# A change to a kernel

A Trainium2 kernel in raw Bass. Each change is traced through the code before it is run; then its result is given, and at the end why.

## The inputs

From the reference program:

~~~python
kernel_name = 'mk_metaformer_d2_conv_nchw256_r2_0f2673'
~~~

The reference program's inputs, by name, type and shape:

~~~text
x: float32 [2, 128, 48, 48]
L0_conv_qkv_w: float32 [384]
L0_conv_qkv_b: float32 [384]
L0_conv_out_w: float32 [128, 128]
L0_conv_pos_table: float32 [225, 8]
L0_ffn_router_w: float32 [8, 128]
L0_ffn_w1: float32 [8, 128, 128]
L0_ffn_b1: float32 [8, 128]
L0_ffn_w2: float32 [8, 128, 128]
L0_ffn_b2: float32 [8, 128]
L1_conv_W1: float32 [1, 1, 9, 1, 1]
L1_conv_W2: float32 [32, 1, 9, 9]
L1_conv_conv1_w: float32 [32, 128]
L1_conv_conv1_b: float32 [32]
L1_conv_conv2_w: float32 [128, 32]
L1_conv_conv2_b: float32 [128]
L1_conv_gn1_g: float32 [32]
L1_conv_gn1_b: float32 [32]
L1_conv_gnm_g: float32 [32]
L1_conv_gnm_b: float32 [32]
L1_conv_gn2_g: float32 [128]
L1_conv_gn2_b: float32 [128]
L1_ffn_gate_w: float32 [128, 16]
L1_ffn_gate_b: float32 [16]
L1_ffn_w1: float32 [16, 128, 256]
L1_ffn_w2: float32 [16, 128, 256]
L1_ffn_w3: float32 [16, 256, 128]
~~~

## The kernel

This version passes the check below. Parts that the changes do not touch are left out, as marked.

~~~python
import concourse.bass as bass
# ... lines 2 to 8 stand in the diff
    ACT = mybir.ActivationFunctionType
    AX = mybir.AxisListType.X
    ds = bass.ds
    P = 128
    NB = 2
    IMG = 48
    NT = IMG * IMG
    TT = NT // P
    HEADS, HD, WS, WK = 8, 16, 4, 8
    NW = IMG // WS
    HW_ = NW // 2
    STEPS = 2 * NW
    Q = WS * WS
    KEYS = WK * WK
    GRID = NW + 1
    GROW = GRID * Q
    TG = 3
    NG = TT // TG
    EX = (8, 16)
    RING = 4
    GW = 1
    BITS = 4
    J = -(-((2 * NT + (P - 1) * EX[1]) // P) // RING) * RING
    WORDS = J // RING
    EMAX = max(EX)
    DG = TG * P
# ... lines 35 to 40 stand in the diff
    KX, KA = 9, 3
    names = {}
    ctx = ExitStack()
    with ctx:
        def sb(name, shape, dt=fp32):
            return ctx.enter_context(nc.sbuf_tensor(name, shape, dt))
        def S(name):
            if name not in names:
# ... lines 49 to 62 stand in the diff
        VT = [big[:, o + k * W:o + (k + 1) * W].rearrange("p (n c) -> p n c", c=P) for k in range(4)]
        o += 4 * W
        QBD = [big[:, o + k * W:o + (k + 1) * W].rearrange("p (w m) -> p w m", m=P // 2) for k in range(4)]
        W12 = big[:, 0:EX[1] * 512].rearrange("p (e h) -> p e h", h=512)
        W3 = sb("w3", [P, EX[1], 2, P])
        n = EX[0] * P
        moe0 = sb("moe0_or_conv1", [P, 2 * n])
        W1E, W2E = (moe0[:, k * n:(k + 1) * n].rearrange("p (e c) -> p e c", c=P) for k in range(2))
        B1C = sb("moe0_b1", [P, EX[0]])
        B2D = sb("moe0_b2", [ROWS, DG])
        CM = [sb(f"chan_major{b}", [P, NT]) for b in range(NB)]
        o = 2 * HALF
# ... lines 75 to 81 stand in the diff
        att2 = sb("att2_or_moe", [P, 14 * P])
        PTB = gath[:, 8 * W:12 * W]
# ... lines 84 to 90 stand in the diff
        o += 38 + 224
# ... lines 92 to 97 stand in the diff
        BIAS = sb("pos_bias", [P, KEYS])
        OWT = sb("out_w", [P, P])
        OWP = sb("out_w_parity", [P, 2, P])
# ... lines 101 to 107 left out
        GB = sb("gate_b", [P, EX[1]])
# ... lines 109 to 113 left out
        RT = sb("route", [P, 6, EMAX * TT])
        RS = sb("route_small", [P, 8, EMAX])
        RV = sb("route_rows", [P, 4, TT])
        RV4 = sb("route_packed", [P, J // RING])
        EJ = sb("expert_cmp", [P, EMAX * J // 2])
        EPK = [sb(f"experts_of_tiles{b}", [P, WORDS], i32) for b in range(NB)]
# ... lines 120 to 125 stand in the diff
            views = [att2[:, o + k * width:o + (k + 1) * width] for k in range(n)]
            o += n * width
            return views
        XTS, SG, HID = carve(2, P), carve(2, 256), carve(4, 256)
        W12S = [CM[0][:, k * 512:(k + 1) * 512].rearrange("p (a c) -> p a c", c=P) for k in range(RING)]
        XTS += [CM[0][:, RING * 512 + k * P:RING * 512 + (k + 1) * P] for k in range(2)]
        o = 0
        CMT = [a.rearrange("p (g n) -> p g n", n=P) for a in carve(NB, NG * P)]
# ... lines 134 to 143 stand in the diff
            return a[:, :].rearrange("p (r w h q) -> p r w h q", w=HW_, h=2, q=Q)[:, wy, :, hf, :]
        def attend(step, n):
            def at(k):
                b, s = divmod(n - k, STEPS)
                return (n - k, b, s // 2) if 0 <= b < NB else None
            step(n % 2, at)
# ... lines 150 to 156 left out
        def normed(*ln):
# ... lines 158 to 170 left out
        half, shared = DN // 2, NB * STEPS
# ... lines 172 to 185 left out
            *every(2, 4, groups("AN", "LR", 0, 0)), (19, ("LG", 0, 1)), (20, ("RC", 0, 1, 0)), (21, ("RE", 0, 1)), *every(22, 1, choice(0, 1, 1, 6)),
# ... lines 187 to 190 left out
            *every(56, 2, groups("AN", "XL", 0)), (61, ("XC", 0)), (62, ("XCE", 0)), (62, ("GN", "XC", 0)), (65, ("GS", "XC", 0)), (67, ("GQ", "XC", 0)),
            (69, ("XCH", 0)), *every(71, 1, taps(0, 0, 54)), (89, ("GN", "XM", 0)), (91, ("GS", "XM", 0)), (93, ("GQ", "XM", 0)), (95, ("XMH", 0)),
            *every(96, 1, [("XU", 0, n) for n in range(4)])])
        order += [*normed("XL", 1), *[("XU", 0, n) for n in range(4, 8)], ("GN", "XU", 0), *groups("XG", 1), ("GS", "XU", 0), ("GQ", "XU", 0),
                  ("XC", 1), ("XCE", 1), ("GN", "XC", 1), ("GS", "XC", 1), ("GQ", "XC", 1), ("XCH", 1), *groups("XUH", 0),
                  *taps(1, 0, 9), *groups("XZ", 0), *groups("AN", "XL", 1), *taps(1, 9, 24), *routing(1, 0), *taps(1, 24, 54),
                  *choice(1, 0, 1, 6), ("GN", "XM", 1), ("GS", "XM", 1), ("RP", 0), ("GQ", "XM", 1), ("XMH", 1), ("RS", 0),
                  *[("XU", 1, n) for n in range(8)], ("GN", "XU", 1), ("GS", "XU", 1), ("GQ", "XU", 1), *groups("XUH", 1), *groups("XZ", 1),
# ... lines 199 to 217 left out
        def ln_wait(eng, *ph):
            k = on_act(*ph)
            eng.wait_ge(S("ln_done_act" if k else "ln_done_dve"), lt_of[k].index(ph) + 1)
        def ln_wait_all(eng, *ln):
            for k in (False, True):
                mine = [g for g in range(NG) if on_act(*ln, g) == k]
                if mine:
                    ln_wait(eng, *ln, mine[-1])
        def t_bank(n):
            return banks[t_banks[n]]
        def t_wait_full(eng, n):
            eng.wait_ge(S("t_full"), n + 1)
        def t_wait_read(eng, n):
            eng.wait_ge(S(f"t_read{t_banks[n]}"), t_turn[n] + 1)
        def t_wait_bank(eng, n):
            if t_turn[n]:
                eng.wait_ge(S(f"t_read{t_banks[n]}"), t_turn[n])
            if n >= behind_attention:
                eng.wait_ge(S("attn_y"), NB * NW)
        def t_wait_all_read(eng, *ph):
            last = [group_no[(*ph, g)] for g in range(NG)]
            for k in sorted({t_banks[n] for n in last}):
                t_wait_read(eng, max(n for n in last if t_banks[n] == k))
# ... lines 241 to 255 left out
        def gn_cols(ph):
            name, b = ph
# ... lines 258 to 268 stand in the diff
                    phases[name](*where)
        def tile_groups(eng, b, step, lag, experts=True):
            E = EX[1]
            words = EPK[b]
            held = eng.alloc_register(name=f"word_before_{eng.engine.name}{b}") if experts else None
            top = 2 ** (BITS * RING) - 1
            word = {}
            def group(q, h, w, first=False, last=False):
                word["before"] = eng.snap(held, min_val=0, max_val=top) if experts and not first else None
                def load():
                    if experts and not last:
                        word["now"] = eng.value_load(words[0:1, ds(w, 1)], min_val=0, max_val=top)
                for r in range(RING if not last else lag):
                    def expert(k):
                        slot = r - k
                        bits = word["now"] if slot >= 0 else word["before"]
                        shift = BITS * (slot % RING)
                        return (bits >> shift) & (E - 1) if shift else bits & (E - 1)
                    step(q * RING + r, r, h, expert, load)
                if experts and not last:
                    eng.reg_mov(held, word["now"])
            n = J // RING
            turns = (n - 2) // 2
            group(0, 0, 0, first=True)
            group(1, 1, 1)
            with eng.Fori(1, turns + 1) as turn:
                for h in range(2):
                    group(turn * 2 + h, h, turn * 2 + h)
            for q in range(2 * turns + 2, n):
                group(q, q % 2, q)
            group(n, n % 2, None, last=True)
        @block.sync
        def _(sp):
            for b in range(NB):
                sp.dma_start(XT[b][:, :, :], x_tok[b]).then_inc(S(f"x_in{b}"), 16)
                if b == 0:
                    sp.dma_start(CON[:, :], consts).then_inc(S("consts_in"), 16)
# ... lines 306 to 311 left out
            sp.dma_start(W1E[:, :, :], moe0_w1).then_inc(S("moe0_in"), 16)
            sp.dma_start(W2E[:, :, :], moe0_w2).then_inc(S("moe0_in"), 16)
            sp.dma_start(B1C[:, :], moe0_b1).then_inc(S("moe0_in"), 16)
            sp.dma_start(B2D[:, :], moe0_b2).then_inc(S("moe0_in"), 16)
            sp.dma_start(W3[:, :, :, :], moe1_w3).then_inc(S("moe1_in"), 16)
            def grid(b):
                return xv_dram[b].rearrange("(y x n) c -> y x n c", y=GRID, x=GRID)
# ... lines 319 to 325 stand in the diff
            def window_right(b):
                v = grid(b)
# ... lines 328 to 331 left out
            def window_bottom(b):
                sp.wait_ge(S(f"window_right{b}"), 16 * WS)
                rows = xv_dram[b].rearrange("(y x a f) c -> y x a (f c)", y=GRID, x=GRID, a=WS)
                sp.dma_start(rows[NW], rows[NW - 1][:, WS - 1:WS].broadcast_to([GRID, WS, WS * P])).then_inc(S(f"window_bottom{b}"), 16)
            def values(n):
# ... lines 337 to 344 left out
                for yb in range(2):
                    src = grid(b)[row + yb][hf:hf + NW].rearrange("(n w x) q c -> w (x q) n c", w=2, x=2)
                    for wl in range(2):
# ... lines 348 to 356 stand in the diff
                sp.dma_start(comb_dram[b][P:NG * ROWS, :], CMS[0:NG * ROWS - P, P:2 * P]).then_inc(S(f"comb_stored{b}"), 16)
                sp.wait_ge(S(f"comb_stored{b}"), 32)
                sp.dma_start(CMT[b][0:ROWS, :, :], comb_dram[b].rearrange("(g r) p -> r g p", r=ROWS)).then_inc(S(f"comb_rows{b}"), 16)
            def gates(k):
                b, q = divmod(k, 2 * NG)
                if k >= 3:
# ... lines 363 to 398 stand in the diff
                values(n)
                if n == 3:
# ... lines 401 to 408 left out
            sp.wait_ge(S("probs"), NB * STEPS)
            gates(0)
            sp.wait_ge(S("p_transposed"), NB * STEPS)
            gates(1)
            sp.wait_ge(S("weighed"), NB * STEPS)
            gates(2)
            sp.wait_ge(S("attn_y"), NB * NW)
            sp.wait_ge(S("scores"), NB * STEPS)
            for k in range(3, 4 * NG):
                gates(k)
                if k - 3 < EX[1] // 2:
                    e = 2 * (k - 3)
# ... lines 421 to 442 stand in the diff
                    nc.gpsimd.tensor_tensor(TOEP[:, a * KX:(a + 1) * KX, 32 * r:32 * r + 32], I32.unsqueeze(1).broadcast_to([P, KX, 32]),
                                            W2R[:, 4 * a - r + 3, :].unsqueeze(2).broadcast_to([P, KX, 32]), ALU.mult)
            nc.gpsimd.tensor_scalar(BAND[:, :], DJ[:, 0:32], W1C[:, 1:2], None, ALU.mult).then_inc(S("band"), 1)
            for j in range(1, 7):
                nc.gpsimd.tensor_scalar(BND[:, :], DJ[:, 32 * j:32 * j + 32], W1C[:, j + 1:j + 2], None, ALU.mult).then_inc(S("band"), 1)
                pool.wait_ge(S("band"), 2 * j)
                nc.gpsimd.tensor_tensor(BAND[:, :], BAND[:, :], BND[:, :], ALU.add).then_inc(S("band"), 1)
                pool.wait_ge(S("band"), 2 * j + 1)
            for r in range(4):
                blk = TOEP[32 * r:32 * r + 32, KX + KX // 2, 32 * r:32 * r + 32]
                nc.gpsimd.tensor_tensor(blk, blk, BAND[32 * r:32 * r + 32, :], ALU.add).then_inc(S("toeplitz"), 1)
                pool.wait_ge(S("toeplitz"), r + 1)
            def queries(n, b, row):
                if n % STEPS == 0:
                    pool.wait_ge(S("q_ready"), NG * (b + 1))
# ... lines 458 to 460 left out
                nc.gpsimd.tensor_tensor(out_, of_step(QY[b], row, n % 2).unsqueeze(2).broadcast_to([P, HW_, HEADS // 2, Q]),
                                        HM.unsqueeze(1).unsqueeze(3).broadcast_to([P, HW_, HEADS // 2, Q]),
                                        ALU.mult).then_inc(S("qbd"), 1)
            def shift(n):
# ... lines 465 to 467 left out
                nc.gpsimd.tensor_tensor(sb_, sb_, MXS[:, hf, :].unsqueeze(2).broadcast_to([P, HW_, KEYS]), ALU.subtract).then_inc(S("shifted"), 1)
            def norm(n):
# ... lines 470 to 475 left out
                nc.gpsimd.tensor_tensor(pn, pe_, RRC[:, hf, :].unsqueeze(2).broadcast_to([P, HW_, KEYS]), ALU.mult).then_inc(S("probs"), 1)
            def att(hf, at):
# ... lines 478 to 486 left out
            def add_normed(*ph):
                *ln, g = ph
                b, tiles = ln[-1], slice(g * TG, (g + 1) * TG)
                ln_wait(pool, *ph)
                nc.gpsimd.tensor_tensor(XT[b][:, tiles, :], XT[b][:, tiles, :], TN[b][:, tiles, :], ALU.add).then_inc(S(f"normed_added{b}"), 1)
            def dense(n):
                if n < DN:
# ... lines 494 to 497 left out
                    nc.gpsimd.tensor_tensor(HB[n % DRING], HB[n % DRING], GB_[k % 3][:, n % 4, :], ALU.mult).then_inc(S("gated"), 1)
            def pad(b):
                if b == 1:
                    pool.wait_ge(S("y_used"), DN)
# ... lines 502 to 525 stand in the diff
                hf = n % 2
                if n % STEPS == 0:
                    t_wait_all_read(pe, "LNA", b)
# ... lines 529 to 567 left out
            def att(hf, at):
# ... lines 569 to 597 left out
            def dense(n):
# ... lines 599 to 630 left out
            def route_b(b):
                E = EX[1]
# ... lines 633 to 635 left out
            def moe(b):
                if b == 0:
                    pe.wait_ge(S("moe1_in"), 16 * (1 + EX[1] // 2))
                    for k in range(NB):
                        t_wait_all_read(pe, "RT", 1, k)
                pe.wait_ge(S(f"experts{b}"), 1)
                def tx(j, r, h):
                    if r == 0:
                        pe.wait_ge(S(f"xs_in{h}"), (j - RING * h) * (16 // (2 * RING)) + 16 * (1 + b * through_buffer(h)))
                    if not isinstance(j, int) or b or j >= 2:
                        pe.wait_ge(S("xt_out"), j - 1 + b * J)
                    nc.tensor.transpose(banks[r % 2][:, 0:P], XS[h * RING + r], IDN).then_inc(S("x_transposed"), 1)
                def hid(j, r):
                    pe.wait_ge(S("xt_out"), j + 1 + b * J)
                    pe.wait_ge(S("w12_copied"), j + 1 + b * J)
                    if not isinstance(j, int) or b or j >= 2:
                        pe.wait_ge(S("hid1"), j - 1 + b * J)
                    for a in range(4):
                        ins = nc.tensor.matmul(banks[2 + r % 2][:, a * P:(a + 1) * P], W12S[r][:, a, :], XTS[r][:, :], start=True, stop=True)
                    ins.then_inc(S("h_full1"), 1)
                def ym(j, r, e):
                    if isinstance(j, int) and j == 0 and b == 0:
                        pe.wait_ge(S("routed1"), 1)
                    pe.wait_ge(S("hid1"), j + 1 + b * J)
                    if not isinstance(j, int) or b or j >= 2:
                        pe.wait_ge(S("y_ready"), j - 1 + b * J)
                    for a in range(2):
                        ins = nc.tensor.matmul(banks[6 + r % 2][:, 0:P], HID[r][:, a * P:(a + 1) * P], W3[:, ds(e, 1), a, :],
                                               start=(a == 0), stop=(a == 1))
                    ins.then_inc(S("y_full1"), 1)
                def step(j, r, h, expert, load):
                    ok = lambda k: not isinstance(j, int) or 0 <= j - k < J
                    if ok(0):
                        tx(j, r, h)
                    if ok(2):
                        hid(j - 2, (r + 2) % RING)
                    if r == 0:
                        load()
                    if ok(4):
                        ym(j - 4, r, expert(4))
                tile_groups(pe, b, step, 4)
# ... lines 677 to 682 left out
            def conv1(b):
# ... lines 684 to 709 left out
            def conv2(b, n):
# ... lines 711 to 723 left out
            run(LNA=lambda *w: normed_group(pe, "LNA", *w), A=lambda n: attend(att, n), YA=attended, RT=lambda *w: normed_group(pe, "RT", *w), LG=logits, RX=comb_rows,
                D=dense, RP=route_b, M=moe, XG=lambda *w: normed_group(pe, "XG", *w), XC=conv1, XT=taps, GS=group_stats, XU=conv2, XZ=conv_sum)
        @block.scalar
        def _(act):
# ... lines 728 to 743 left out
            def evac(dst, *ph):
                n, g = group_no[ph], ph[-1]
                t_wait_full(act, n)
                t_read(nc.scalar.activation(dst[:, g * TG * P:(g + 1) * TG * P], t_bank(n)[:, 0:TG * P], ACT.Copy), n)
            def lna(b, g):
# ... lines 749 to 755 left out
                nc.scalar.activation(QY[b][:, g * TG * P:(g + 1) * TG * P], src, ACT.Identity, bias=QS[:, 1:2], scale=QS[:, 0:1]).then_inc(S("q_ready"), 1)
# ... lines 757 to 773 left out
            def o_out(n, b, row):
# ... lines 775 to 778 left out
                nc.scalar.activation(OS[row % 2][:, :, hf].rearrange("p a w q -> p w a q"), banks[6 + hf][:, 0:192].rearrange("p (w a q) -> p w a q", a=2, q=Q),
                                     ACT.Identity, bias=VB, scale=VW).then_inc(S("o_out"), 1)
            def y_out(b, row):
                act.wait_ge(S("projected"), row + 1 + b * NW)
                nc.scalar.activation(QY[b][:, :].rearrange("p (r w h q) -> p r w h q", w=HW_, h=2, q=Q)[:, row].rearrange("p w h q -> p h w q"),
                                     banks[1][:, 0:NW * Q].rearrange("p (h w q) -> p h w q", h=2, q=Q), ACT.Copy).then_inc(S("attn_y"), 1)
            def att(hf, at):
# ... lines 786 to 793 left out
            def logit_exp(l, b):
# ... lines 795 to 798 left out
                nc.scalar.activation(RT[:, 1, 0:TT * EX[l]], RT[:, 0, 0:TT * EX[l]], ACT.Exp).then_inc(S("logit_exp"), 1)
            def dense(n):
                if n < DN:
                    act.wait_ge(S("h_full"), n + 1)
                    if n >= DRING:
                        act.wait_ge(S("y_used"), n - DRING + 1)
                    e = n % EX[0]
                    nc.scalar.activation(HB[n % DRING], banks[HBANK[n % 2]][:, 0:DG], ACT.Gelu, bias=B1C[:, e:e + 1]).then_inc(S("gelu"), 1)
            def moe(b):
                def xt(j, r):
                    act.wait_ge(S("x_transposed"), j + 1 + b * J)
                    if not isinstance(j, int) or b or j >= RING:
                        act.wait_ge(S("h_full1"), j + 1 - RING + b * J)
                    nc.scalar.activation(XTS[r][:, :], banks[r % 2][:, 0:P], ACT.Copy).then_inc(S("xt_out"), 1)
                def nonlin(j, r):
                    act.wait_ge(S("h_full1"), j + 1 + b * J)
# ... lines 815 to 833 stand in the diff
                nc.scalar.activation(gv[:, 6:7], gv[:, 5:6], ACT.Sqrt).then_inc(S("gn_std"), 1)
            def gn_coef(name, b):
                act.wait_ge(S("gn_coef"), gns.index((name, b)) + 1)
                return {"bias": GVB[b][:, 8:9], "scale": GVB[b][:, 7:8]}
            def conv1(b):
                act.wait_ge(S("conv1"), b + 1)
                if b == 1:
                    act.wait_ge(S("y_used"), DN)
                for hh in range(2):
                    nc.scalar.activation(HC[b][:, hh, :], banks[C1[b][hh]][:, 0:HALF], ACT.Identity, bias=C1B).then_inc(S("hc_ready"), 1)
            def conv_padded(b):
# ... lines 845 to 850 left out
            def conv_mid(b):
# ... lines 852 to 855 left out
            def conv2(b, n):
# ... lines 857 to 859 left out
                nc.scalar.activation(cm[:, hh * NW * NW // 2:(hh + 1) * NW * NW // 2, r, :],
                                     banks[UP[b][n % len(UP[b])]][:, 0:HALF].rearrange("p (n x) -> p n x", x=WS),
                                     ACT.Identity, bias=C2B).then_inc(S("up_out"), 1)
            def conv_out(b, g):
                norm = gn_coef("XU", b)
                cols = slice(g * DG, (g + 1) * DG)
                nc.scalar.activation(QY[b][:, cols], CM[b][:, cols], ACT.Relu, **norm).then_inc(S("z3_ready"), 1)
            def route_a(l, b, g):
                if l == 1:
                    act.wait_ge(S("z3_ready"), (b + 1) * NG)
# ... lines 870 to 876 stand in the diff
            def link(ins):
                chain[0] += 1
                ins.then_inc(S("dve_chain"), 1)
                dve.wait_ge(S("dve_chain"), chain[0])
            tt, ts = nc.vector.tensor_tensor, nc.vector.tensor_scalar
# ... lines 882 to 886 left out
            def layer_norm(*ph):
# ... lines 888 to 898 left out
                ts(lv[:, 3, :], lv[:, 3, :], 1.0 / P, eps, ALU.mult, ALU.add).then_inc(S("ln_var"), 1)
            def coefficients(*ph):
# ... lines 901 to 903 left out
                nc.vector.scalar_tensor_tensor(lv[:, 6, :], lv[:, 0, :], -1.0, lv[:, 5, :], ALU.mult, ALU.mult).then_inc(S("ln_coef"), 1)
# ... lines 905 to 912 left out
            def prepare():
                dve.wait_ge(S("consts_in"), 64)
                ts(QS[:, 0:1], QW, HD ** -0.5, None, ALU.mult)
                ts(QS[:, 1:2], QB, HD ** -0.5, None, ALU.mult).then_inc(S("q_scaled"), 1)
# ... lines 917 to 922 left out
            def keys(b, g):
                n = group_no[("LNA", b, g)]
                if b == 1:
                    t_wait_full(dve, n)
                    ts(QY[b][:, g * TG * P:(g + 1) * TG * P], t_bank(n)[:, 0:TG * P], QS[:, 0:1], QS[:, 1:2], ALU.mult, ALU.add).then_inc(S("q_ready"), 1)
                dve.wait_ge(S("q_ready"), b * NG + g + 1)
                t_read(ts(KG[b][:, 2 * g:2 * g + 2, 0:NW * Q], t_bank(n)[:, 0:TG * P].rearrange("p (v n) -> p v n", v=2), KW, KB, ALU.mult, ALU.add), n)
            def edges(k):
                t_wait_all_read(dve, "LNA", k)
                right = KG[k].rearrange("p y (x a e) -> p x y a e", a=WS, e=WS)
                link(nc.vector.tensor_copy(right[:, NW, 0:NW], right[:, NW - 1, 0:NW, :, WS - 1:WS].broadcast_to([P, NW, WS, WS])))
                rows = KG[k].rearrange("p y (x a e) -> p y a x e", a=WS, e=WS)
# ... lines 935 to 945 left out
            def sums(n):
                hf = n % 2
                dve.wait_ge(S("exps"), n + 1)
                nc.vector.tensor_reduce(RSM[:, hf, :], three(PE_[hf]), AX, ALU.add).then_inc(S("summed"), 1)
# ... lines 950 to 953 left out
            def att(hf, at):
# ... lines 955 to 958 left out
            def add_group(m, b, g):
                t_wait_full(dve, m)
                xt = XT[b][:, g * TG:(g + 1) * TG, :]
# ... lines 962 to 967 left out
            def route_views(l):
                E = EX[l]
                return (lambda k: RT[:, k, 0:TT * E].rearrange("p (t e) -> p t e", e=E), [RV[:, k, :] for k in range(4)],
                        lambda v: v.unsqueeze(2).broadcast_to([P, TT, E]), lambda v: v.unsqueeze(1).broadcast_to([P, TT, E]))
            def choose(l, b, piece):
# ... lines 973 to 975 left out
                if piece == 0:
# ... lines 977 to 982 left out
                    else:
# ... lines 984 to 986 left out
                        tt(row(0), row(0), over_e(v[0]), ALU.subtract).then_inc(S("logit_shift"), 1)
# ... lines 988 to 992 left out
                if piece in (2, 3):
# ... lines 994 to 999 left out
                    if k == 0:
                        link(nc.vector.scalar_tensor_tensor(row(1), row(2), -2.0, row(1), ALU.mult, ALU.add))
                if piece == 4:
                    if l:
                        tt(row(5), row(2), row(3), ALU.add).then_inc(S("chosen"), 1)
                    link(tt(v[2], v[0], v[1], ALU.add))
# ... lines 1006 to 1015 stand in the diff
                    parts = [RT[:, k, 0:c].rearrange("p (g t e) -> p g t e", e=E, t=TG) for k in range(2)]
                    tt(COMB[:, :, :, :].rearrange("p g e t -> p g t e"), parts[0], parts[1], ALU.add).then_inc(S("comb_set"), 1)
            def comb_rows(b):
# ... lines 1019 to 1025 left out
            def dense(n):
                if n >= DLAG and (n - DLAG) % EX[0] == EX[0] - 1:
                    added((n - DLAG) // EX[0])
            def added(gg):
                b, g = divmod(gg, NG)
                dve.wait_ge(S(f"normed_added{b}"), g + 1)
                dve.wait_ge(S("y_used"), EX[0] * (gg + 1))
                xt = XT[b][:, g * TG:(g + 1) * TG, :]
                tt(xt, xt, banks[YBANK[gg % 2]][:, 0:DG].rearrange("p (t c) -> p t c", c=P), ALU.add).then_inc(S("y_read"), 1)
# ... lines 1035 to 1040 left out
            def slots(b):
# ... lines 1042 to 1080 left out
                nc.vector.tensor_copy(EPK[b][:, :], RV4[:, 0:WORDS]).then_inc(S(f"experts{b}"), 1)
            def moe(b):
                def weights(j, r, e):
                    if not isinstance(j, int) or b or j >= RING:
                        dve.wait_ge(S("h_full1"), j + 1 - RING + b * J)
                    nc.vector.tensor_copy(W12S[r].rearrange("p a c -> p (a c)"),
                                          W12[:, ds(e, 1), :].rearrange("p a c -> p (a c)")).then_inc(S("w12_copied"), 1)
                def first(j, r):
                    dve.wait_ge(S("silu"), j + 1 + b * J)
# ... lines 1090 to 1101 stand in the diff
                    dve.wait_ge(S("moe1_in"), 16 * (1 + EX[1] // 2))
                dve.wait_ge(S(f"experts{b}"), 1)
# ... lines 1104 to 1118 stand in the diff
                    ins = nc.vector.bn_stats(GST[:, k, :], a)
                link(ins)
                link(nc.vector.bn_aggr(gv[:, 2:4], GST[:, 0:len(chunks), :]))
                ts(gv[:, 0:1], gv[:, 2:3], 1.0, None, ALU.mult)
                link(tt(gv[:, 4:5], gv[:, 2:3], gv[:, 2:3], ALU.mult))
                tt(gv[:, 1:2], gv[:, 4:5], gv[:, 3:4], ALU.add).then_inc(S("gn_in"), 1)
# ... lines 1125 to 1129 left out
                ts(gv[:, 5:6], gv[:, 5:6], 1e-5, None, ALU.add).then_inc(S("gn_var"), 1)
# ... lines 1131 to 1134 left out
                tt(gv[:, 8:9], beta, gv[:, 10:11], ALU.subtract).then_inc(S("gn_coef"), 1)
            def conv1(b):
                dve.wait_ge(S("hc_ready"), 2 * (b + 1))
                gn(("XC", b), [HC[b][:, hh, :] for hh in range(2)], N1G, N1B)
            def conv_mid(b):
                dve.wait_ge(S("conv2"), b + 1)
                dve.wait_ge(S("hp_ready"), b + 1)
                gn(("XM", b), [banks[TAP[b][hh]][:, 0:HALF] for hh in range(2)], NMG, NMB)
            def conv2(b):
# ... lines 1144 to 1146 left out
            def conv_sum(b, g):
                if g == 0:
                    dve.wait_ge(S(f"normed_added{b}"), 2 * NG)
                add_group(group_no[("XZ", b, g)], b, g)
                t_wait_read(dve, group_no[("XZ", b, g)])
# ... lines 1152 to 1156 left out
def constants():
    import numpy as np
    P, E, J, TT = 128, 16, 52, 18
    p = np.arange(P)
    j = np.arange(7)[:, None, None] + 1
    d = ((p[None, :, None] % 32) - np.arange(32)[None, None, :] + 4 == j)
    cols = [np.eye(P), p[:, None] < p[None, :], np.ones((P, P)),
            ((p[:, None] % 32) // 2 == (p[None, :] % 32) // 2) / 8.0, (p[:, None] // 8 == p[None, :] // 8) / 8.0,
# ... lines 1165 to 1171 stand in the diff
    import concourse.bacc as _bacc
    from concourse import mybir as _mybir
    from concourse.bass_utils import run_bass_kernel_spmd as _run
    a = {k: np.asarray(v) for k, v in inputs.items()}
    P = 128
    x = a["x"].reshape(2, P, 12, 4, 12, 4).transpose(0, 2, 4, 3, 5, 1).reshape(2, 18, P, P).transpose(0, 2, 1, 3)
# ... lines 1178 to 1186 left out
    w2_rows = np.zeros((4, 32, 12, 9), np.float32)
    for r in range(4):
        for m in range(12):
            if 0 <= m - 3 + r < 9:
                w2_rows[r, :, m] = w2[:, m - 3 + r]
# ... lines 1192 to 1197 stand in the diff
        "out_wT": a["L0_conv_out_w"].T, "conv1_wT": a["L1_conv_conv1_w"].T, "conv2_wT": np.tile(a["L1_conv_conv2_w"].T, (4, 1)),
        "w2_rows": w2_rows.reshape(P, 12, 9), "w1_conv": bc(a["L1_conv_W1"].reshape(9)),
        "router_wT": a["L0_ffn_router_w"].T, "gate_wT": a["L1_ffn_gate_w"], "gate_b": bc(a["L1_ffn_gate_b"]),
# ... lines 1201 to 1207 stand in the diff
    for name in arrays:
        arrays[name] = np.ascontiguousarray(arrays[name])
        args.append(nc.dram_tensor("in_" + name, arrays[name].shape, _mybir.dt.from_np(arrays[name].dtype), kind="ExternalInput").ap())
    args.append(nc.dram_tensor("out", (2, P, 18, P), _mybir.dt.float32, kind="ExternalOutput").ap())
# ... lines 1212 to 1215 left out
~~~

## The check

Each version is built for the chip and then run in the instruction-level simulator with its race detector on. The run must end, and the outputs must be finite and agree with the reference within bounds. A version can fail by a data race, a semaphore race, a deadlock, NaN or inf, wrong values, a read of memory that it has not written, or a refusal by the build. The simulator fills memory that was never written with NaN and refuses most reads of bytes that still belong to an earlier tile. The race detector takes semaphore waits and drains, with what follows from them, as order. Queue order serves between TensorE's matmuls and transposes, except in the row-tile case below; on another engine it does not order a compute instruction's write after an earlier compute instruction's read, whatever the distance. It also counts as data races, when nothing orders them, two engines on one PSUM bank and 32-partition quadrant, reads included; two matmuls from different row tiles of one tiling mode into one bank and quadrant; and two Pool instructions in which different Q7 cores both read or both write the same 16 partitions, the cores being counted from each operand's start partition. A wait on an engine's compute instruction covers its earlier compute instructions. Most reads of SBUF or PSUM bytes last written under another tensor's name are refused, padding included.

## Change 1, to the kernel above

~~~diff
--- before.py
+++ after.py
@@ -2,7 +2,7 @@
 from concourse import mybir
 from contextlib import ExitStack
 def metaformer_program(nc, x_tok, params, consts, pos_bias, out_wT, conv1_wT, conv2_wT, w2_rows, w1_conv,
-                       router_wT, gate_wT, gate_b, moe0_w1, moe0_w2, moe0_b1, moe0_b2, moe1_w12, moe1_w3, out):
+                       router_wT, gate_wT, gate_b, moe0_w1, moe0_w2, moe0_b1, moe0_b2, moe1_w12, moe1_w3, pad_rows, out):
     fp32 = mybir.dt.float32
     i32 = mybir.dt.int32
     ALU = mybir.AluOpType
@@ -35,6 +35,8 @@
     DN = NB * NG * EX[0]
     DLAG, DRING = 4, 5
     ROWS = EX[0] * TG
+    XR = P + 2
+    YRING = 2 * TT // RING
     C4 = 32
     CB, CX = NW + 2, IMG + 8
     HALF = NT // 4 // 2
@@ -49,14 +51,15 @@
                 names[name] = ctx.enter_context(nc.semaphore(name))
             return names[name]
         banks = [ctx.enter_context(nc.psum_tensor(f"bank{i}", [P, 512], fp32)) for i in range(8)]
-        xs_dram = [nc.dram_tensor(f"sorted_x{b}", (J * P, P), fp32).ap() for b in range(NB)]
-        ys_dram = [nc.dram_tensor(f"sorted_y{b}", (J * P, P), fp32).ap() for b in range(NB)]
+        xs_dram = [nc.dram_tensor(f"sorted_x{b}", (J * P, XR), fp32).ap() for b in range(NB)]
+        yt_dram = [nc.dram_tensor(f"returned{b}", (2 * NT + J * P, P), fp32).ap() for b in range(NB)]
         xv_dram = [nc.dram_tensor(f"windows{b}", (GRID * GROW, P), fp32).ap() for b in range(NB)]
         comb_dram = [nc.dram_tensor(f"combine{b}", (NG * ROWS, P), fp32).ap() for b in range(NB)]
         XT = [sb(f"residual{b}", [P, TT, P]) for b in range(NB)]
-        TN = [sb(f"normed{b}", [P, TT, P]) for b in range(NB)]
+        TNR = [sb(f"normed{b}", [P, TT, XR]) for b in range(NB)]
+        TN = [a[:, :, 0:P] for a in TNR]
         QY = [sb(f"qy{b}", [P, NT]) for b in range(NB)]
-        big = sb("padded_or_w12", [P, EX[1] * 512 + 4 * RING * P])
+        big = sb("padded_or_w12", [P, EX[1] * 512 + DRING * DG])
         KG = [big[:, b * GRID * GROW:(b + 1) * GRID * GROW].rearrange("p (y n) -> p y n", n=GROW) for b in range(NB)]
         W = HW_ * KEYS
         o = NB * GRID * GROW
@@ -75,7 +78,7 @@
         HC = [sb("conv_mid", [P, 2, HALF]), moe0[:, 0:o].rearrange("p (h n) -> p h n", n=HALF)]
         HP = [sb("conv_padded", [P, CB, CX]), moe0[:, o:o + CB * CX].rearrange("p (a x) -> p a x", x=CX)]
         gath = sb("gathered_or_att", [P, 2 * TT * P])
-        G = [gath[:, k * TT * P:(k + 1) * TT * P].rearrange("p (t c) -> p t c", c=P) for k in range(2)]
+        YR = [gath[:, k * P:(k + 1) * P] for k in range(YRING * RING)]
         GB_ = [gath[:, k * 4 * DG:(k + 1) * 4 * DG].rearrange("p (e n) -> p e n", n=DG) for k in range(3)]
         SB_, PE_ = ([gath[:, (2 * k + h) * W:(2 * k + h + 1) * W] for h in range(2)] for k in range(2))
         PN_ = [gath[:, (4 + k) * W:(5 + k) * W] for k in range(4)]
@@ -84,7 +87,7 @@
         PTS = [PTB[:, 2 * h * W:2 * (h + 1) * W].rearrange("p (n w m) -> p n w m", w=2, m=P) for h in range(2)]
         OS = [att2[:, (2 + h) * W:(3 + h) * W].rearrange("p (a h w q) -> p a h w q", a=2, h=2, q=Q) for h in range(2)]
         TOEP = sb("toeplitz", [P, KA * KX, P])
-        CON = sb("consts", [P, 5 * P + HEADS // 2 + 2 + 32 + 7 * 32 + EMAX + J + TT + RING])
+        CON = sb("consts", [P, 5 * P + HEADS // 2 + 2 + 32 + 7 * 32 + EMAX + J + TT + RING + TT])
         IDN, TRI, ONE, G2, G8 = (CON[:, k * P:(k + 1) * P] for k in range(5))
         o = 5 * P
         HM, PAR, I32, DJ = CON[:, o:o + 4], CON[:, o + 4:o + 6], CON[:, o + 6:o + 38], CON[:, o + 38:o + 38 + 224]
@@ -92,6 +95,7 @@
         REV, JI, T128 = CON[:, o:o + EMAX], CON[:, o + EMAX:o + EMAX + J], CON[:, o + EMAX + J:o + EMAX + J + TT]
         o += EMAX + J + TT
         POW = CON[:, o:o + RING]
+        HOME = CON[:, o + RING:o + RING + TT]
         PRM = sb("params", [P, 16])
         (QW, QB, KW, KB, VW, VB, C1B, N1G, N1B, NMG, NMB, C2B, N2G, N2B) = (PRM[:, k:k + 1] for k in range(14))
         QS = sb("q_scaled", [P, 2])
@@ -120,6 +124,9 @@
         COMB = sb("combine", [P, NG, EX[0], TG])
         POS = [sb(f"slot{b}", [P, 2, TT], i32) for b in range(NB)]
         GATE = [sb(f"gate{b}", [P, 2, TT]) for b in range(NB)]
+        NEXT = [sb(f"second_tail{b}", [P, TT, 2]) for b in range(NB)]
+        HOMES = [sb(f"home_of_slot{b}", [P, J], i32) for b in range(NB)]
+        GSLOT = [sb(f"gate_of_slot{b}", [P, J]) for b in range(NB)]
         o = 0
         def carve(n, width):
             nonlocal o
@@ -134,10 +141,10 @@
         CMS = carve(1, 2 * P)[0]
         o = EX[1] * 512
         HB = [big[:, o + k * DG:o + (k + 1) * DG] for k in range(DRING)]
-        XG, YG = ([big[:, o + (2 * k + h) * RING * P:o + (2 * k + h + 1) * RING * P].rearrange("p (r c) -> p r c", c=P)
-                   for h in range(2)] for k in range(2))
-        XS, YS = ([g[h][:, r, :] for h in range(2) for r in range(RING)] for g in (XG, YG))
-        ZER = sb("zeros", [P, 512])
+        XG = [big[:, o + h * RING * XR:o + (h + 1) * RING * XR].rearrange("p (r c) -> p r c", c=XR) for h in range(2)]
+        XS = [XG[h][:, r, 0:P] for h in range(2) for r in range(RING)]
+        YL = [[a[:, k * 6 * P:(k + 1) * 6 * P] for a in pair for k in range(NG // 2)]
+              for pair in (QY, [t[:, :, :].rearrange("p t c -> p (t c)") for t in TNR])]
         GST = sb("gn_stats", [P, 6, 6])
         GVB = [sb(f"gn_values{b}", [P, 12]) for b in range(NB)]
         def of_step(a, wy, hf):
@@ -258,11 +265,12 @@
             return banks[{"XC": C1, "XM": TAP, "XU": UP}[name][b][0]][:, DG:DG + 2]
         def through_buffer(h):
             return (J // RING + 1 - h) // 2
-        def ys_free(eng, b, j, r, h):
-            if r == 0 and (not isinstance(j, int) or b or j // RING >= 2):
-                eng.wait_ge(S(f"ys_out{h}"), (j - RING * h) * (16 // (2 * RING)) + 16 * b * through_buffer(h))
-        def gather_part(t):
-            return t // TG if t < TT - 1 else NG
+        def ring_turn(b, q):
+            return divmod(b * (J // RING) + q, YRING)
+        def y_rows_out(eng, b):
+            last = b * (J // RING) + J // RING - 1
+            for k in range(YRING):
+                eng.wait_ge(S(f"y_sent{k}"), 16 * RING * ((last - k) // YRING + 1))
         def run(**phases):
             for name, *where in order:
                 if name in phases:
@@ -319,7 +327,7 @@
             def windows_out(b):
                 ln_wait_all(sp, "LNA", b)
                 two = grid(b)[0:NW].rearrange("(g two) x n c -> two g x n c", two=2)
-                tn = TN[b][:, :, :].rearrange("p (g k) c -> p k g c", k=TG)
+                tn = TN[b].rearrange("p (g k) c -> p k g c", k=TG)
                 for k, half, x0, p0, p1 in ((0, 0, 0, 0, P), (1, 0, 8, 0, P // 2), (1, 1, 0, P // 2, P), (2, 1, 4, 0, P)):
                     dst = two[half][:, x0:x0 + (p1 - p0) // Q].rearrange("g x n c -> (x n) g c")
                     sp.dma_start(dst, tn[p0:p1, k]).then_inc(S(f"window_rows{b}"), 16)
@@ -348,9 +356,9 @@
                         p0 = KEYS * wl + 2 * Q * yb
                         sp.dma_start(VT[n % 4][p0:p0 + 2 * Q], src[wl]).then_inc(S(f"v_in{n % 4}"), 16)
             def zero_fill(b):
-                v = xs_dram[b].rearrange("(n r p) c -> n p r c", p=P, r=RING)
                 for n in range(J // RING):
-                    sp.dma_start(v[n], ZER[:, :].rearrange("p (r c) -> p r c", c=P)).then_inc(S(f"sorted_zero{b}"), 16)
+                    rows = slice(n * RING * P, (n + 1) * RING * P)
+                    sp.dma_start(xs_dram[b][rows, :], pad_rows[rows, :]).then_inc(S(f"sorted_zero{b}"), 16)
             def combine_rows(b):
                 t_wait_read(sp, group_no[("RX", b)])
                 sp.dma_start(comb_dram[b][0:P, :], CMS[:, 0:P]).then_inc(S(f"comb_stored{b}"), 16)
@@ -363,36 +371,21 @@
                     sp.wait_ge(S("gated"), 4 * (k - 2))
                 rows = comb_dram[b][q * 4 * TG:(q + 1) * 4 * TG, :].rearrange("r p -> (r p)")
                 sp.dma_start(GB_[k % 3].rearrange("p e n -> p (e n)"), rows.unsqueeze(0).broadcast_to([P, 4 * DG])).then_inc(S(f"gates{k % 3}"), 16)
-            def moe(b):
-                n = J // RING
-                ys = ys_dram[b].rearrange("(q r p) c -> q p r c", p=P, r=RING)
-                def load(q, h, b=b):
-                    xs = xs_dram[b].rearrange("(q r p) c -> q p r c", p=P, r=RING)
-                    if not isinstance(q, int) or q >= 2:
-                        sp.wait_ge(S("x_transposed"), RING * (q - 1) + b * J)
-                    elif b:
-                        sp.wait_ge(S("x_transposed"), b * J)
-                    sp.dma_start(XG[h], xs[ds(q, 1)].rearrange("o p r c -> p (o r) c")).then_inc(S(f"xs_in{h}"), 16)
-                def store(q, h):
-                    sp.wait_ge(S("y_ready"), RING * (q + 1) + b * J)
-                    sp.dma_start(ys[ds(q, 1)].rearrange("o p r c -> p (o r) c"), YG[h]).then_inc(S(f"ys_out{h}"), 16)
-                def load_first(b):
-                    sp.wait_ge(S(f"scattered{b}"), 16 * 2 * TT)
-                    for q in range(2):
-                        load(q, q, b)
-                if b == 0:
-                    load_first(0)
-                turns = (n - 2) // 2
-                with sp.Fori(0, turns) as turn:
-                    for h in range(2):
-                        load(turn * 2 + (2 + h), h)
-                        store(turn * 2 + h, h)
-                for q in range(2 * turns, n):
-                    if q + 2 < n:
-                        load(q + 2, q % 2)
-                    elif q == n - 1 and b == 0:
-                        load_first(1)
-                    store(q, q % 2)
+            def sorted_rows(b, q):
+                xs = xs_dram[b].rearrange("(q r p) c -> q p r c", p=P, r=RING)
+                if q == 0:
+                    sp.wait_ge(S(f"scattered{b}"), 16 * TT)
+                if q >= 2 or b:
+                    sp.wait_ge(S("x_transposed"), RING * max(q - 1, 0) + b * J)
+                    sp.wait_ge(S("tails_read"), max(q - 1, 0) + b * (J // RING))
+                sp.dma_start(XG[q % 2], xs[q]).then_inc(S(f"xs_in{q % 2}"), 16)
+            def returned_rows(b):
+                y_rows_out(sp, b)
+                for k in range(NB if b == 0 else 0):
+                    t_wait_all_read(sp, "XZ", k)
+                rows = yt_dram[b][0:2 * NT, :].rearrange("(p g n) c -> g p (n c)", g=NG, n=2 * TG)
+                for g in range(NG):
+                    sp.dma_start(YL[b][g], rows[g]).then_inc(S(f"y_back{b}{g}"), 16)
             windows_out(0)
             window_right(0)
             for n in range(NB * STEPS):
@@ -421,22 +414,23 @@
                     sp.dma_start(W12[:, e:e + 2], moe1_w12[:, e:e + 2]).then_inc(S("moe1_in"), 16)
                 if k == 2 * NG - 1:
                     combine_rows(1)
-            sp.wait_ge(S("zeros_set"), 1)
             for b in range(NB):
                 zero_fill(b)
-            moe(0)
-            moe(1)
-            for b in range(NB):
-                for g in range(NG):
-                    sp.wait_ge(S("out_ready"), b * NG + g + 1)
-                    sp.dma_start(out[b, :, g * TG:(g + 1) * TG, :], XT[b][:, g * TG:(g + 1) * TG, :]).then_inc(S("out_stored"), 16)
+            for q in range(J // RING):
+                sorted_rows(0, q)
+            for q in range(J // RING):
+                sorted_rows(1, q)
+            returned_rows(0)
+            returned_rows(1)
             sp.wait_ge(S("out_stored"), 16 * NB * NG)
         @block.gpsimd
         def _(pool):
-            nc.gpsimd.memset(ZER[:, :], 0.0).then_inc(S("zeros_set"), 1)
             nc.gpsimd.memset(HP[0][:, :, :], 0.0).then_inc(S("pad_zero"), 1)
             nc.gpsimd.memset(PTB, 0.0).then_inc(S("pt_zero"), 1)
             pool.wait_ge(S("consts_in"), 64)
+            for b in range(NB):
+                nc.gpsimd.tensor_scalar(TNR[b][:, :, P], HOME, 1.0, None, ALU.mult).then_inc(S("homes_set"), 1)
+                nc.gpsimd.tensor_scalar(NEXT[b][:, :, 0], HOME, float(TG), None, ALU.add).then_inc(S("homes_set"), 1)
             pool.wait_ge(S("small_in"), 16 * 7)
             for a in range(KA):
                 for r in range(4):
@@ -502,24 +496,31 @@
                     nc.gpsimd.memset(HP[1][:, :, :], 0.0).then_inc(S("pad_zero"), 1)
             def scatter(b):
                 pool.wait_ge(S(f"routed{b}"), 1)
+                pool.wait_ge(S("first_gates"), b + 1)
+                pool.wait_ge(S("homes_set"), 2 * NB)
                 pool.wait_ge(S(f"sorted_zero{b}"), 16 * (J // RING))
+                half = TT // 2
+                def rows(k, t, done):
+                    nc.gpsimd.indirect_dma_start(xs_dram[b], bass.IndirectOffsetOnAxis(ap=POS[b][:, k, t:t + 1], axis=0),
+                                                 TNR[b][:, t, :], None).then_inc(S(done), 16)
                 for t in range(TT):
-                    for k in range(2):
-                        nc.gpsimd.indirect_dma_start(xs_dram[b], bass.IndirectOffsetOnAxis(ap=POS[b][:, k, t:t + 1], axis=0),
-                                                     TN[b][:, t, :], None).then_inc(S(f"scattered{b}"), 16)
-            def gather(b):
+                    rows(0, t, f"first_sent{b}{t // half}")
                 for h in range(2):
-                    pool.wait_ge(S(f"ys_out{h}"), 16 * (b + 1) * through_buffer(h))
-                if b == 0:
-                    pool.wait_ge(S("gated"), DN)
-                for t in range(TT):
-                    if b and t % TG == 0:
-                        pool.wait_ge(S("out_ready"), t // TG + 1)
-                    for k in range(2):
-                        nc.gpsimd.indirect_dma_start(G[k][:, t, :], None, ys_dram[b],
-                                                     bass.IndirectOffsetOnAxis(ap=POS[b][:, k, t:t + 1], axis=0)
-                                                     ).then_inc(S(f"gathered{gather_part(t)}"), 16)
-            run(A=lambda n: attend(att, n), AN=add_normed, D=dense, XC=pad, RS=scatter, F=gather)
+                    part = slice(h * half, (h + 1) * half)
+                    pool.wait_ge(S(f"first_sent{b}{h}"), 16 * half)
+                    nc.gpsimd.tensor_scalar(TNR[b][:, part, P:XR], NEXT[b][:, part, :], 1.0, None, ALU.mult).then_inc(S("second_tails"), 1)
+                    pool.wait_ge(S("second_tails"), 2 * b + h + 1)
+                    for t in range(h * half, (h + 1) * half):
+                        rows(1, t, f"scattered{b}")
+            def send_back(b):
+                for j in range(J):
+                    k = ring_turn(b, j // RING)[1]
+                    if j % RING == 0:
+                        pool.wait_ge(S("tails_read"), b * (J // RING) + j // RING + 1)
+                    pool.wait_ge(S("y_ready"), b * J + j + 1)
+                    nc.gpsimd.indirect_dma_start(yt_dram[b], bass.IndirectOffsetOnAxis(ap=HOMES[b][:, j:j + 1], axis=0),
+                                                 YR[k * RING + j % RING], None).then_inc(S(f"y_sent{k}"), 16)
+            run(A=lambda n: attend(att, n), AN=add_normed, D=dense, XC=pad, RS=scatter, M=send_back)
         @block.tensor
         def _(pe):
             def scores(n, b, row):
@@ -815,19 +816,27 @@
                     if not isinstance(j, int) or b or j >= 2:
                         act.wait_ge(S("hid1"), j - 1 + b * J)
                     nc.scalar.activation(SG[r % 2][:, :], banks[2 + r % 2][:, 0:256], ACT.Silu).then_inc(S("silu"), 1)
-                def tail(j, r, h):
+                def tail(j, r):
+                    turn, k = ring_turn(b, j // RING)
                     act.wait_ge(S("y_full1"), j + 1 + b * J)
-                    ys_free(act, b, j, r, h)
-                    nc.scalar.activation(YS[h * RING + r], banks[6 + r % 2][:, 0:P], ACT.Copy).then_inc(S("y_ready"), 1)
-                def step(j, r, h, expert, load):
-                    ok = lambda k: not isinstance(j, int) or 0 <= j - k < J
-                    if ok(0):
-                        xt(j, r)
-                    if ok(2):
-                        nonlin(j - 2, (r + 2) % RING)
-                    if ok(4):
-                        tail(j - 4, r, 1 - h)
-                tile_groups(act, b, step, 4, experts=False)
+                    if r == 0:
+                        act.wait_ge(S("tails_read"), b * (J // RING) + j // RING + 1)
+                        if turn:
+                            act.wait_ge(S(f"y_sent{k}"), 16 * RING * turn)
+                    nc.scalar.activation(YR[k * RING + r], banks[6 + r % 2][:, 0:P], ACT.Identity, scale=GSLOT[b][:, j:j + 1]).then_inc(S("y_ready"), 1)
+                if b == 0:
+                    act.wait_ge(S("gated"), DN)
+                for j in range(J + 4):
+                    if j < J:
+                        xt(j, j % RING)
+                    if 0 <= j - 2 < J:
+                        nonlin(j - 2, (j - 2) % RING)
+                    if j >= 4:
+                        tail(j - 4, j % RING)
+            def store(b):
+                for g in range(NG):
+                    act.wait_ge(S("out_ready"), b * NG + g + 1)
+                    nc.scalar.dma_start(out[b, :, g * TG:(g + 1) * TG, :], XT[b][:, g * TG:(g + 1) * TG, :]).then_inc(S("out_stored"), 16)
             def gn_sqrt(name, b):
                 gv, n = GVB[b], gns.index((name, b))
                 act.wait_ge(S("gn_var"), n + 1)
@@ -870,7 +879,7 @@
                 evac(CM[b], "RT", l, b, g)
             act.wait_ge(S("consts_in"), 64)
             run(SQ=sqrt_of, LT=normalize, LNA=lna, A=lambda n: attend(att, n), RT=route_a, RE=logit_exp, D=dense, M=moe,
-                XG=lambda b, g: evac(QY[b], "XG", b, g), XCE=conv1, GQ=gn_sqrt, XCH=conv_padded, XMH=conv_mid, XU=conv2, XUH=conv_out)
+                XG=lambda b, g: evac(QY[b], "XG", b, g), XCE=conv1, GQ=gn_sqrt, XCH=conv_padded, XMH=conv_mid, XU=conv2, XUH=conv_out, F=store)
         @block.vector
         def _(dve):
             chain = [0]
@@ -1006,10 +1015,13 @@
                     if l == 0:
                         link(nc.vector.tensor_scalar_max(v[2], v[2], 1e-12))
                     link(nc.vector.reciprocal(v[3], v[2]))
-                    tt(GATE[b][:, 0, :], v[0], v[3], ALU.mult)
-                    ins = tt(GATE[b][:, 1, :], v[1], v[3], ALU.mult)
                     if l == 0:
-                        link(ins)
+                        tt(GATE[b][:, 0, :], v[0], v[3], ALU.mult)
+                        link(tt(GATE[b][:, 1, :], v[1], v[3], ALU.mult))
+                    else:
+                        dve.wait_ge(S("homes_set"), 2 * NB)
+                        tt(TNR[b][:, :, P + 1], v[0], v[3], ALU.mult)
+                        tt(NEXT[b][:, :, 1], v[1], v[3], ALU.mult).then_inc(S("first_gates"), 1)
                 if piece == 5 and l == 0:
                     tt(row(0), row(2), over_e(GATE[b][:, 0, :]), ALU.mult)
                     link(tt(row(1), row(3), over_e(GATE[b][:, 1, :]), ALU.mult))
@@ -1090,12 +1102,18 @@
                     if not isinstance(j, int) or b or j >= RING:
                         dve.wait_ge(S("y_full1"), j + 1 - RING + b * J)
                     tt(HID[r][:, :], SG[r % 2][:, :], banks[2 + r % 2][:, 256:512], ALU.mult).then_inc(S("hid1"), 1)
+                def tails(j, h):
+                    dve.wait_ge(S(f"xs_in{h}"), (j - RING * h) * (16 // (2 * RING)) + 16 * (1 + b * through_buffer(h)))
+                    nc.vector.tensor_copy(HOMES[b][:, ds(j, RING)], XG[h][:, :, P])
+                    nc.vector.tensor_copy(GSLOT[b][:, ds(j, RING)], XG[h][:, :, P + 1]).then_inc(S("tails_read"), 1)
                 def step(j, r, h, expert, load):
                     ok = lambda k: not isinstance(j, int) or 0 <= j - k < J
                     if r == 0:
                         load()
                     if ok(0):
                         weights(j, r, expert(0))
+                        if r == RING - 1:
+                            tails(j - r, h)
                     if ok(2):
                         first(j - 2, (r + 2) % RING)
                 if b == 0:
@@ -1104,15 +1122,10 @@
                 tile_groups(dve, b, step, 4)
             def combine(b):
                 for g in range(NG):
-                    for part in range(g, g + (2 if g == NG - 1 else 1)):
-                        tiles = [t for t in range(g * TG, (g + 1) * TG) if gather_part(t) == part]
-                        dve.wait_ge(S(f"gathered{part}"), 16 * 2 * len(tiles) * (b + 1))
-                        for k in range(2):
-                            for t in tiles:
-                                ins = nc.vector.scalar_tensor_tensor(XT[b][:, t, :], G[k][:, t, :], GATE[b][:, k, t:t + 1], XT[b][:, t, :], ALU.mult, ALU.add)
-                            if k == 0:
-                                link(ins)
-                    ins.then_inc(S("out_ready"), 1)
+                    xt = XT[b][:, g * TG:(g + 1) * TG, :].rearrange("p t c -> p (t c)")
+                    dve.wait_ge(S(f"y_back{b}{g}"), 16)
+                    link(tt(xt, xt, YL[b][g][:, 0:DG], ALU.add))
+                    tt(xt, xt, YL[b][g][:, DG:2 * DG], ALU.add).then_inc(S("out_ready"), 1)
             def gn(ph, chunks, gamma, beta):
                 gv, n = GVB[ph[1]], gns.index(ph)
                 for k, a in enumerate(chunks):
@@ -1165,7 +1178,8 @@
             (p[:, None] // 16) % 4 == np.arange(4)[None, :], (p[:, None] // 16) % 2 == np.arange(2)[None, :],
             p[:, None] % 32 == np.arange(32)[None, :], d.transpose(1, 0, 2).reshape(P, 224),
             np.broadcast_to(E - np.arange(E), (P, E)), np.broadcast_to(np.arange(J), (P, J)),
-            np.broadcast_to(128 * np.arange(TT), (P, TT)), np.broadcast_to(16 ** np.arange(4), (P, 4))]
+            np.broadcast_to(128 * np.arange(TT), (P, TT)), np.broadcast_to(16 ** np.arange(4), (P, 4)),
+            p[:, None] * 2 * TT + np.arange(TT) // 3 * 6 + np.arange(TT) % 3]
     return np.ascontiguousarray(np.concatenate([np.asarray(c, np.float32) for c in cols], axis=1))
 def kernel(**inputs):
     import numpy as np
@@ -1192,6 +1206,8 @@
     b2_rows = np.zeros((8, 3, 3, P), np.float32)
     for t in range(3):
         b2_rows[:, t, t] = a["L0_ffn_b2"]
+    pad_rows = np.zeros((52 * P, P + 2), np.float32)
+    pad_rows[:, P] = 2 * 18 * P + np.arange(52 * P)
     bc = lambda v: np.broadcast_to(v, (P,) + v.shape)
     arrays = {
         "x_tok": x, "params": params, "consts": constants(), "pos_bias": pos_bias,
@@ -1201,7 +1217,7 @@
         "moe0_w1": a["L0_ffn_w1"].transpose(1, 0, 2), "moe0_w2": a["L0_ffn_w2"].transpose(1, 0, 2),
         "moe0_b1": a["L0_ffn_b1"].T, "moe0_b2": b2_rows.reshape(24, 3 * P),
         "moe1_w12": np.concatenate([a["L1_ffn_w1"], a["L1_ffn_w2"]], axis=2).transpose(1, 0, 2),
-        "moe1_w3": a["L1_ffn_w3"].reshape(16, 2, P, P).transpose(2, 0, 1, 3),
+        "moe1_w3": a["L1_ffn_w3"].reshape(16, 2, P, P).transpose(2, 0, 1, 3), "pad_rows": pad_rows,
     }
     nc = _bacc.Bacc("TRN2", target_bir_lowering=False, num_devices=1)
     args = []
~~~

### Trace

1. Hunks in order.
   - Signature: `pad_rows` is added.
   - Constants: `XR` = 130, `YRING` = 36//4 = 9.
   - DRAM: `xs_dram` rows widen to 130; `yt_dram` has 4608+6656 rows and replaces `ys_dram`.
   - SBUF: `TNR` is 130 wide with `TN` as its slice, `big` shrinks, 36 `YR` slots lie in `gath`, `HOME` joins `CON`, `NEXT`, `HOMES` and `GSLOT` are new, `YL` aliases `QY` and `TNR`, `ZER` goes.
   - SP: pad fill by DRAM copy, `sorted_rows`, `returned_rows`; stores leave SP.
   - Pool: `homes_set`, two-phase scatter, `send_back`.
   - ACT: static loop with gate scaling, `store`.
   - DVE: gates into tails, `tails`, two-add `combine`.
   - Host: `HOME` values and `pad_rows`.

2. Sizes. J = 6640//128 = 51, rounded to 52, so 13 batches. The `big` tail is 5*384 = 1920 floats; HB fills it exactly and XG needs 2*4*130 = 1040. `YR` needs 36*128 = 4608, all of `gath`. Per partition, the additions are 288 (TNR) + 72 + 288 + 416 + 416 bytes, against removals of 2048 + 512, so space falls.

3. Are home indices a bijection? Host gives `p*36 + t//3*6 + t%3`, and the second copy adds TG = 3. The read-back `"(p g n) c -> g p (n c)"` with g = 6, n = 6 gives 36 rows per p. For p=1, t=4 the homes are 36+6+1 = 43 and 46: group 1, places 1 and 4. `YL[b][g][:, 0:DG]` and `[DG:2*DG]` put both at tile 1 of the group. Pad rows carry 4608 + slot, below 11264 and unique, with gate 0 and x = 0. All are exact in fp32. CON gains 18 columns on both sides, last in order.

4. Scatter. Nine first copies per half increment `first_sent{b}{h}` and Pool waits 144 before it overwrites the tails, so the DMA reads have completed. `first_gates` ≥ b+1 covers both DVE gate writes, `homes_set` ≥ 4 the home columns. `second_tails` waits 2b+h+1 before the next DMAs. SP waits `scattered{b}` ≥ 288, from the second copies only; their issue follows both first_sent waits, so all first copies have landed. Zero fill is complete by `sorted_zero` ≥ 208. The k=0 tail holds the k=0 gate and the second tail the k=1 gate.

5. SP loads. Batches 0 and 1 of b=0 need no reuse wait. q=2 waits x_transposed ≥ 4 and tails_read ≥ 1, exactly batch 0 consumed by both readers. q=12 waits 44 and 11, batch 10. For b=1, q=0 and 1 wait 52 and 13. Do HB bytes under XG still have readers? Pool's `pad(1)` waits `y_used` ≥ DN at XC 1, ahead of RS 0 in `order`, so scattered0 carries it.

6. `tails(j - r, h)`: for q=2, j base 8, h=0, the wait is 8*2+16 = 32, the second load in buffer 0. For q=1 it is 16. At b=1, q=0 it is 16*(1+7) = 128; q=1 gives 16*(1+6) = 112. q=12 of b=0 waits 112. Each is a full count, and the next load on that semaphore waits for this reader. Inside Fori, `ds(j, RING)` takes an expression of the kind W12 takes. The int32 copy of whole fp32 numbers fits; both copies read SBUF with start partition 0, and the increment on the second covers the first.

7. ACT/Pool ring. Batches 0..8 are turn 0; batch 9 goes to k=0, turn 1, and waits y_sent0 ≥ 64. b=1, q=0 is 13: k=4, turn 1, wait 64. The last, 25, is k=7, turn 2, wait 128. Each waits for all four DMAs of every earlier use. In `y_rows_out(0)`, last = 12: k=0..3 wait 128, k=4..8 wait 64. With last = 25, k=0..7 wait 192, k=8 128. Increments of a later turn start only after ACT saw the earlier total, so no foreign increment meets a wait early. First use of `gath` waits `gated` ≥ 96, the last GB_ reads; GB_ filled all 4608 columns after attention had finished.

8. Is there a cycle? At ACT step 4q+4, tail(4q) waits tails_read q+1, set by DVE at step 4q+3. DVE gets there with h_full1 ≥ 4q and first(4q), which needs silu 4q+1, issued at ACT step 4q+2. PE hid(4q+2) needs w12_copied 4q+3, also earlier. SP's load of q+1 depends only on batch q-1. Nothing loops back. At the end ACT reaches j = 55, tail(51), giving 52 y_ready; Pool reads each. PE's y_ready waits keep their counts.

9. Between phases, `returned_rows(0)` sits behind all `sorted_rows(1, q)`. Had DVE run F 0 before M 1, combine(0) would block tails of b=1 and SP could never issue y_back. The order of M and F is in left-out lines 199 to 217 and cannot be settled here; Pool's RS 1 against M 0 causes no cycle either way, since M 0 needs nothing of image 1.

10. YL targets. `returned_rows(0)` overwrites QY[0] and QY[1]; its waits on all XZ bank reads for both images prove the PE transposes of QY ended. `returned_rows(1)` overwrites TNR: the scatters of both images have completed (SP waited both), and Pool's `add_normed` reads come before conv_sum's `normed_added` ≥ 12, which precedes the XZ reads SP waited for. Flattened TNR has 2340 columns, three times 768 = 2304 fit. DMA writes under the owning tensor's name, before DVE reads.

11. Combine: y_back{b}{g} ≥ 16 is one DMA; the first add is linked before the second; `out_ready` increments once per group. ACT stores wait on it, and SP waits `out_stored` ≥ 192 for 12 DMAs. A store from ACT is HWDGE, allowed. The scale `GSLOT[b][:, j:j+1]` is a [P,1] SBUF pointer, which the Trainium skill's "ScalarE activation tables: per-element evaluation and per-set limits" allows with PSUM input.

12. TN as a strided slice: printed uses split or index the tile dimension (`"p (g k) c"`, `[:, tiles, :]`), which works at step 130. Uses in left-out layer-norm lines cannot be judged.

13. Weighing: no printed line gives a fault. The riskiest access is the overwrite of second tails in TNR while first scatters read them, closed by `pool.wait_ge(S(f"first_sent{b}{h}"), 16 * half)`. The remaining doubt is the hidden M/F order and hidden TN views. The forecast is a pass.

Verdict before the run: it passes the check (chance of passing: 80 in 100).

### Result

The version passed the check. It also gave the right result on a Trainium2 chip.

## Why change 1 passed

A near version failed with a semaphore race:

~~~text
SemaphoreRace: SP (I-534) increments semaphore 150:y_back0 from 16 to 32 and is not ordered after DVE (I-10662)'s wait for it >= 16, which can be met by SP (I-519) (incremented it to 16) and also by this update: on hardware the wait may pass after either.
~~~

From that version to this one:

~~~diff
--- before.py
+++ after.py
@@ -386,5 +386,5 @@
                 rows = yt_dram[b][0:2 * NT, :].rearrange("(p g n) c -> g p (n c)", g=NG, n=2 * TG)
                 for g in range(NG):
-                    sp.dma_start(YL[b][g], rows[g]).then_inc(S(f"y_back{g}"), 16)
+                    sp.dma_start(YL[b][g], rows[g]).then_inc(S(f"y_back{b}{g}"), 16)
             windows_out(0)
             window_right(0)
@@ -1124,5 +1124,5 @@
                 for g in range(NG):
                     xt = XT[b][:, g * TG:(g + 1) * TG, :].rearrange("p t c -> p (t c)")
-                    dve.wait_ge(S(f"y_back{g}"), 16 * (b + 1))
+                    dve.wait_ge(S(f"y_back{b}{g}"), 16)
                     link(tt(xt, xt, YL[b][g][:, 0:DG], ALU.add))
                     tt(xt, xt, YL[b][g][:, DG:2 * DG], ALU.add).then_inc(S("out_ready"), 1)
~~~

The passing version holds at the return of rows to SBUF, where SP runs `returned_rows(0)` and then `returned_rows(1)` with no wait on DVE between them; the only waits in `returned_rows(1)` are those of `y_rows_out(sp, b)`, on `y_sent{k}`. So SP may start the second image's row DMAs before DVE's `combine(0)` has passed its waits, and nothing orders them after the first image's DMAs have completed either.

`S(f"y_back{b}{g}")` makes that harmless. Each of the 12 semaphores is incremented by one DMA, by 16, and `dve.wait_ge(S(f"y_back{b}{g}"), 16)` can be met by that DMA alone.

The near version used `y_back{g}` for both images and waited `16 * (b + 1)`. Its message names semaphore `y_back0`: SP's I-534 raises it from 16 to 32, unordered after DVE's I-10662 wait for 16, which I-519 was meant to meet. I-519 and I-534 are group 0 of images 0 and 1, the only two DMAs that raise `y_back0`. The deciding rule, that a wait must not be meetable by another unordered increment, comes from the message. The DMA page gives the chip's side: two DMAs in flight on one semaphore can fill a count with partial completions, so DVE could read `YL[0][0]` before it has landed (not run).

The trace in hindsight. Step 11 decided the point, briefly: "y_back{b}{g} ≥ 16 is one DMA". It did not add that SP waits neither for DVE nor for the first image's row DMAs between the two images, which is why separate names matter; step 13 ranked the tail overwrite as riskiest instead.

Step 4 is false in "their issue follows both first_sent waits". The nine second copies of h = 0 follow only `first_sent{b}0`; the nine of h = 1 follow both. The conclusion stands, since `scattered{b}` reaches 288 only with all 18.

Step 9 is false in "M 0 needs nothing of image 1". In PE's `ym`, the first tile of image 0 runs `pe.wait_ge(S("routed1"), 1)`, so M 0 needs image 1's routing.

Step 9 (order of M and F) and step 12 (`TN` views) rested on left-out lines. The pass settles both: the run neither deadlocked nor gave wrong values.

To carry over. When one engine issues DMAs for two images back to back without waiting for the consumer or for the first DMAs to complete, check that no consumer wait can be met by another image's DMA in place of its own; a semaphore that only its own DMA can raise ensures this.
